# A change to a kernel

A Trainium2 kernel in raw Bass. Each change is traced through the code before it is run; then its result is given, and at the end why.

## The inputs

From the reference program:

~~~python
kernel_name = 'mk_adaln_d2_jaxref_r8_079e14'
~~~

The reference program's inputs, by name, type and shape:

~~~text
L0_attn_x: float32 [16, 512, 128]
L0_attn_A: float32 [128, 16, 16]
L0_attn_Bp: float32 [128, 16]
L0_attn_Cp: float32 [128, 16]
L0_attn_Dp: float32 [128]
L0_attn_Wg: float32 [128, 128]
L0_attn_bg: float32 [128]
L0_attn_gamma: float32 [128]
L0_attn_beta: float32 [128]
L0_ffn_gate_w: float32 [128, 8]
L0_ffn_gate_b: float32 [8]
L0_ffn_expert_w: float32 [8, 128, 128]
L0_ffn_expert_b: float32 [8, 128]
L0_c: float32 [16, 128]
L0_wmod: float32 [128, 768]
L1_attn_Wq: float32 [128, 128]
L1_attn_bq: float32 [128]
L1_attn_Wk: float32 [128, 128]
L1_attn_bk: float32 [128]
L1_attn_Wv: float32 [128, 128]
L1_attn_bv: float32 [128]
L1_attn_Wo: float32 [128, 128]
L1_attn_bo: float32 [128]
L1_ffn_norm_scale: float32 [128]
L1_ffn_gate_w: float32 [128, 8]
L1_ffn_gate_b: float32 [8]
L1_ffn_mlp1_w: float32 [8, 128, 512]
L1_ffn_mlp1_b: float32 [8, 512]
L1_ffn_mlp2_w: float32 [8, 256, 128]
L1_ffn_mlp2_b: float32 [8, 128]
L1_c: float32 [16, 128]
L1_wmod: float32 [128, 768]
~~~

## The kernel

This version passes the check below. Parts that the changes do not touch are left out, as marked.

~~~python
from contextlib import ExitStack
import concourse.bass as bass
from concourse import mybir
from concourse.alu_op_type import AluOpType as ALU
F32 = mybir.dt.float32
BF16 = mybir.dt.bfloat16
I32 = mybir.dt.int32
U32 = mybir.dt.uint32
ACT = mybir.ActivationFunctionType
AX = mybir.AxisListType
P = 128
D = 128
C = 4
N = 16
R = 8
G = D // R
H = 16
HD = D // H
E = 8
I2 = 512
U = 4
EPS = 1e-5
LEVELS = 7
NOWHERE = 1e6
CON = {}
# ... lines 26 to 29 left out
def build(nc, a, out):
    B = a["x"].shape[0]
    NI = B // U
    TILES = B * C
    rows_dram = nc.dram_tensor("rows_dram", [B, len(ROWS) * D], F32).ap()
    taps_dram = nc.dram_tensor("taps_dram", [D, 2 * P], F32)
    ctx = ExitStack()
    names_used = []
    with ctx:
        def sb(name, shape, dt=F32, scope=ctx):
            names_used.append(name)
            return scope.enter_context(nc.sbuf_tensor(f"{name}_{len(names_used)}", shape, dt))
        phase_sems = []
        passed = nc.alloc_semaphore(name="passed")
        def sem(name):
            phase_sems.append(nc.alloc_semaphore(name=name))
            return phase_sems[-1]
        def hold(eng, semaphore, value, i=None):
# ... lines 48 to 56 left out
        ps = ctx.enter_context(nc.psum_tensor("ps", [P, 8, 512], F32))
        con = sb("con", [P, CON_W])
        def k(name, parts=P):
            at, width = CON[name]
            return con[0:parts, at:at + width]
# ... lines 62 to 64 left out
        x_tok = sb("x_tok", [P, TILES, D])
# ... lines 66 to 69 left out
        states_of = sb("states_of", [P, G, 3, P], scope=ssm)
        TO_STATE, CARRY, TO_OUT = range(3)
        toep = [sb(f"toep{u}", [P, R, P], scope=ssm) for u in range(U)]
# ... lines 73 to 84 stand in the diff
            a_in = sb("a_in", [P, 2, G, N], scope=sc)
            a1t = sb("a1t", [P, G, Q], scope=sc)
            odd = sb("odd", [P, QR], scope=sc)
# ... lines 88 to 94 stand in the diff
            wmod = sb("wmod", [P, 2, 6 * D], scope=sc)
            vecs = sb("vecs", [B, 2, D], scope=sc)
# ... lines 97 to 100 left out
            NT1 = U * C
            st = sb("st", [P, TILES, 6], scope=sc)
            mv = sb("mv", [P, TILES, 2], scope=sc)
            rstd = sb("rstd", [P, TILES], scope=sc)
            shift = sb("shift", [P, TILES], scope=sc)
            nrm = [sb(f"nrm{j}", [P, C, D], scope=sc) for j in range(NB)]
            h_t = [sb(f"h_t{u}", [P, C * P], scope=sc) for u in range(U)]
            wmod_room = wmod[:, :, :].rearrange("p l d -> p (l d)")
            sig = [wmod_room[:, u * C * P:(u + 1) * C * P] for u in range(3)] + [sb("sig3", [P, C * P], scope=sc)[:, :]]
            s_x = [sem(f"s_x{j}") for j in range(NI)]
            s_con = sem("s_con")
            s_zero = sem("s_zero")
            s_a = sem("s_a")
            s_c = sem("s_c")
            s_wm = sem("s_wm")
            s_par = sem("s_par")
            s_bc = sem("s_bc")
            s_odd = sem("s_odd")
# ... lines 119 to 125 left out
            s_seed = sem("s_seed")
            s_sqt = sem("s_sqt")
            s_sqtc = sem("s_sqtc")
            s_a1 = sem("s_a1")
            s_cbd = sem("s_cbd")
            s_sqc = sem("s_sqc")
# ... lines 132 to 136 left out
            s_tout = sem("s_tout")
            s_t0 = sem("s_first_toep")
            s_st = sem("p1_stats")
            s_mv = sem("p1_mean_var")
            s_ve = sem("p1_var_eps")
# ... lines 142 to 148 stand in the diff
            s_gs = sem("p1_gate")
# ... lines 150 to 160 stand in the diff
                def _(sp):
                    sp.dma_start(con[:, :], a["con"]).then_inc(s_con, 16)
                    with nc.allow_non_contiguous_dma(reason="small state matrices"):
                        sp.dma_start(a_in[:, 0, :, :], a["A"].rearrange("r n g m -> (r n) g m")).then_inc(s_a, 16)
                    sp.dma_start(ccol[:, :], a["C_col"]).then_inc(s_bc, 16)
# ... lines 166 to 193 stand in the diff
                    sp.wait_ge(s_t0, U * 16)
                @block.gpsimd
                def _(pool):
                    nc.gpsimd.memset(cbd[:, :, :], 0.0).then_inc(s_zero, 1)
                    nc.gpsimd.memset(dcol[:, :], 0.0).then_inc(s_zero, 1)
                    nc.gpsimd.memset(taps[:, :, 0:P], 0.0).then_inc(s_zero, 1)
                    nc.gpsimd.memset(states_of[:, :, CARRY, :], 0.0).then_inc(s_zero, 1)
                    def roots(i):
                        ts = slice(i * NT1, (i + 1) * NT1)
                        pool.wait_ge(s_mv, i + 1)
# ... lines 204 to 222 stand in the diff
                    def statistics(many):
                        for t in range(seen[0], seen[0] + many):
                            if t % NT1 == 0:
                                dve.wait_ge(s_x[t // NT1], 16)
                            last = nc.vector.bn_stats(st[:, t, :], x_tok[:, t, :])
                        last.then_inc(s_st, many)
                        dve.wait_ge(s_st, seen[0] + many)
                        for t in range(seen[0], seen[0] + many):
                            last = nc.vector.bn_aggr(mv[:, t, :], st[:, t, :])
# ... lines 232 to 237 stand in the diff
                                                sig[b % U].rearrange("p (c t) -> p c t", c=C), ALU.mult).then_inc(s_xr, 1)
                    def put(b):
                        dve.wait_ge(s_xt, b + 1)
                        dst = xg[:, :, b * C:(b + 1) * C]
                        nc.vector.tensor_copy(dst.rearrange("p d c -> p c d"), ps[:, BACK1 + b % 2, :].rearrange("p (c d) -> p c d", c=C)).then_inc(s_w, 1)
                    gates = [(ga0[:, :], sign[0:B, 0:D]), (rowv[:, 4, :], sign[0:B, D:2 * D]),
                             (mod_t[:, GB0, :], sign[:, 2 * D:2 * D + B]), (mod_t[:, GA1, :], sign[:, 2 * D + B:2 * D + 2 * B])]
# ... lines 245 to 251 stand in the diff
                            return
                        dve.wait_ge(s_dv, n)
# ... lines 254 to 271 left out
                    nc.vector.tensor_reduce(odd[:, :], k("group_of").rearrange("p (j q) -> p q j", q=QR), AX.X, ALU.add).then_inc(s_odd, 1)
                    dve.wait_ge(s_odd, 1)
                    dve.wait_ge(s_bc, 2 * 16)
# ... lines 275 to 291 stand in the diff
                            if lv < LEVELS - 1:
                                nc.vector.tensor_copy(power_t[:, gs, m:2 * m + Q], squared(q, 1)[:, :, 0:m + Q]).then_inc(s_sqtc, 1)
# ... lines 294 to 318 stand in the diff
                        if b < B:
                            keep(b)
                        if b == 0:
                            dve.wait_ge(s_fin, 1)
                            nc.vector.tensor_copy(taps[:, :, P:2 * P], ps[:, FIN, :].rearrange("p (g m) -> p g m", m=P)).then_inc(s_tapc, 1)
# ... lines 324 to 329 stand in the diff
                def _(act):
                    with nc.allow_non_contiguous_dma(reason="small state matrices"):
                        act.dma_start(a_in[:, 1, :, :], a["A_t"].rearrange("r n g m -> (r n) g m")).then_inc(s_a, 16)
                    act.wait_ge(s_c, 16)
                    nc.scalar.activation(sg_t[:, :, :], c_t[:, :, :], ACT.Sigmoid).then_inc(s_sig, 1)
                    def modulation():
                        act.wait_ge(s_modT, 1)
                        for j in range(8):
                            last = nc.scalar.activation(mod_t[:, j, :], ps[:, 6, 16 * j:16 * j + B], ACT.Copy,
# ... lines 339 to 341 left out
                        nc.scalar.activation(ga0[:, :], ps[0:B, 7, 0:D], ACT.Copy)
# ... lines 343 to 360 stand in the diff
                                nc.scalar.activation(power[:, gs, m:2 * m + Q], squared(q, 0)[:, :, 0:m + Q], ACT.Copy).then_inc(s_sqc, 1)
# ... lines 362 to 372 stand in the diff
                            act.wait_ge(s_xr, b - U + 1)
# ... lines 374 to 431 stand in the diff
                            last = nc.tensor.transpose(ps[:, TURN + b % 2, c * P:(c + 1) * P], nrm[b % NB][:, c, :], ident)
                        last.then_inc(s_nt, 1)
                    def gate(b):
# ... lines 435 to 437 left out
                        nc.tensor.matmul(ps[:, GATE + b % 2, :], wg[:, :], h_t[b % U][:, :], start=True, stop=True).then_inc(s_gm, 1)
                    def back(b):
# ... lines 440 to 442 left out
                        for c in range(C):
                            last = nc.tensor.transpose(ps[:, BACK1 + b % 2, c * P:(c + 1) * P], nrm[b % NB][:, c, :], ident)
                        last.then_inc(s_xt, 1)
                    def final(n):
                        bank = FIN + n % 2
# ... lines 448 to 473 stand in the diff
                    for b in range(B + 1):
                        if b + 1 < B:
                            turned(b + 1)
                        if b < B:
# ... lines 478 to 487 stand in the diff
            carry = [sb(f"carry{u}", [P, R, TS], scope=sc) for u in range(U)]
            s_toep = [sem(f"p2_toep{u}") for u in range(U)]
# ... lines 490 to 502 left out
            class Group:
# ... lines 504 to 516 left out
                def channels(self, v, first=0, many=R):
                    at = (self.i * U + v) * R + first
# ... lines 519 to 616 left out
        with ExitStack() as sc:
# ... lines 618 to 625 left out
            which = sb("which", [K3, 2], scope=sc)
# ... lines 627 to 677 left out
                    def load(w):
                        src = rows_dram[w:w + 1, 0:2 * D]
                        sp.dma_start(rows[w % W][:, :, :], src.rearrange("o (j d) -> (o j) d", d=D).partition_broadcast(P)).then_inc(s_rows[w % W], 16)
# ... lines 681 to 830 left out
                    def statistics(w):
                        for c in range(C):
                            last = nc.vector.bn_stats(halves[:, c, :], features_of(w * C + c))
                        last.then_inc(s["y_sum"], 1)
                        done(dve, "y_sum", w)
                        for c in range(C):
                            last = nc.vector.bn_aggr(moments[:, w * C + c, :], halves[:, c, :])
                        last.then_inc(s["y_sq"], 1)
                        done(dve, "y_sq", w)
# ... lines 840 to 1000 left out
        VE = HD + 1
        PAY = D + 4
        S = 2
        SP = S * P
# ... lines 1005 to 1022 left out
        first = sb("first", [P, E])
# ... lines 1024 to 1035 left out
        with ExitStack() as sc:
# ... lines 1037 to 1052 left out
            which = sb("which", [3, 2], scope=sc)
# ... lines 1054 to 1058 left out
            mv = [sb(f"mv{j}", [P, C, 2], scope=sc) for j in range(2)]
# ... lines 1060 to 1066 left out
            qk = [sb(f"qk{j}", [P, 2, C * P], scope=sc) for j in range(2)]
            ex = sb("ex", [P, 2, C * P], scope=sc)
            lg = sb("lg", [P, 2, C * P], scope=sc)
            v1 = [sb(f"v1{j}", [P, C, VE, H], scope=sc) for j in range(2)]
# ... lines 1071 to 1074 left out
            skv = [sb(f"skv{j}", [P, C - 1, VE, H], scope=sc) for j in range(2)]
# ... lines 1076 to 1113 left out
            NUM = 4
            Q_PS, K_PS, V_PS = 5, 6, 7
            DEN, X_TURN, STATE = 5, 5, 5
            WO, SPREAD, PAY_TURN, RANK = 6, 6, 6, 6
            BACK, K1, LOGIT = 7, 7, 7
            GROUPS = P // (2 * H)
# ... lines 1120 to 1130 left out
            gs = [nrm0[v][:, :, :].rearrange("p c d -> p (c d)").rearrange("p (f t) -> p f t", f=2) for v in range(2)]
# ... lines 1132 to 1135 left out
            Q = 8
# ... lines 1137 to 1150 left out
            class Tiles:
# ... lines 1152 to 1170 left out
                def at(self, v, many=1):
# ... lines 1172 to 1174 left out
                def packed(self, ahead=0):
                    i = self.i + ahead
                    at = slice(i, i + 1) if isinstance(i, int) else bass.ds(i, 1)
# ... lines 1178 to 1191 left out
            def tile(w, c):
                return x_tok[:, w * C + c, :]
            def seq(w):
                return x_tok[:, w * C:(w + 1) * C, :]
            def of_tile(ap, w, c):
                return ap[:, w * C + c:w * C + c + 1]
# ... lines 1198 to 1204 stand in the diff
                    sp.dma_start(bkf[:, :], a["bqkv"][D:QK].partition_broadcast(3)).then_inc(s["first"], 16)
                    sp.dma_start(wqkv[:, :], a["Wqkv_t"]).then_inc(s["first"], 16)
                    sp.dma_start(b2f, a["b2"].rearrange("e d -> (e d)").partition_broadcast(3)).then_inc(m["bias"], 16)
                    with nc.allow_non_contiguous_dma(reason="one number per partition"):
                        sp.dma_start(bq[:, :], a["bqkv"][0:D].rearrange("(p o) -> p o", o=1)).then_inc(s["first"], 16)
                        by_slot = a["bqkv"][QK:3 * D].rearrange("(h e) -> h e", e=HD)
                        for e in range(HD):
                            sp.dma_start(bv[e * H:(e + 1) * H, :], by_slot[:, e:e + 1]).then_inc(s["slots"], 16)
                        sp.dma_start(ns[:, :], a["ns"].rearrange("(p o) -> p o", o=1)).then_inc(s["weights"], 16)
                    wo_by_slot = a["Wo_t"].rearrange("(h e) d -> h e d", e=HD)
                    for e in range(HD):
                        sp.dma_start(wo[e * H:(e + 1) * H, :], wo_by_slot[:, e, :]).then_inc(s["slots"], 16)
# ... lines 1217 to 1219 left out
                    def load(w):
                        sp.dma_start(rows[w % W][:, :, :], rows_dram[w:w + 1, 2 * D:5 * D].rearrange("o (j d) -> (o j) d", d=D).partition_broadcast(P)).then_inc(
                            s_rows[w % W], 16)
# ... lines 1223 to 1247 left out
                    def body(t, steps):
                        for v in steps:
                            at = t.row(v)
# ... lines 1251 to 1270 left out
                def _(pool):
# ... lines 1272 to 1274 left out
                    nc.gpsimd.tensor_copy(low_heads[:, 0:H], k("head_of"))
                    nc.gpsimd.tensor_copy(high_heads[:, H:2 * H], k("head_of"))
                    for c in range(C):
                        at = 2 * H * (c - 1) if c else H
# ... lines 1279 to 1289 left out
                    def send(w, i):
                        if exists(w):
# ... lines 1292 to 1295 left out
                            t, slot = i // 2, i % 2
# ... lines 1297 to 1326 left out
                def _(act):
# ... lines 1328 to 1442 left out
                    def feat(w):
                        if exists(w):
# ... lines 1445 to 1448 left out
                            nc.scalar.activation(f_t[w % 2][:, :], ps[:, X_TURN, :], ACT.Identity, bias=mod_t[:, SA1, w:w + 1],
                                                 scale=mod_t[:, CA1, w:w + 1]).then_inc(s["feat"], 1)
# ... lines 1451 to 1521 left out
                    def body(t, steps):
                        first = isinstance(t.i, int) and t.i == 0
# ... lines 1524 to 1551 left out
                def _(dve):
# ... lines 1553 to 1572 left out
                    for j in range(2):
# ... lines 1574 to 1577 left out
                        nc.vector.tensor_tensor(b2f[:, :], b2f[:, :], b2r[:, :], ALU.subtract).then_inc(m["split"], 1)
# ... lines 1579 to 1587 left out
                    nc.vector.tensor_copy(earlier[:, :], k("before"))
                    nc.vector.memset(eps[:, :], EPS)
                    nc.vector.memset(restart[:, :, 0:1], 0.0)
                    nc.vector.memset(restart[:, :, 1:C + 1], 1.0)
# ... lines 1592 to 1598 stand in the diff
                        need(dve, "fold", 1)
                        nc.vector.scalar_tensor_tensor(mod_t[:, GA_BO, :], mod_t[:, GA1, :], bvo[:, :], mod_t[:, GA_BO, :], ALU.mult, ALU.add).then_inc(s["folded"], 1)
                    def divided(w):
                        if exists(w):
# ... lines 1603 to 1605 left out
                            nc.vector.tensor_tensor(g_t[:, :], ps[:, NUM, :], rb[:, :], ALU.mult).then_inc(s["att"], 1)
                    def weighted(w, c):
                        if exists(w):
                            g = w * C + c
                            need(dve, "tri", g + 1)
                            need(dve, "qk", w + 1)
                            need(dve, "red", g - 1)
                            q_in = qk[w % 2][:, 0, c * P:(c + 1) * P].unsqueeze(1).to_broadcast([P, HD, P])
# ... lines 1614 to 1623 left out
                    def corrected(w):
                        if exists(w):
# ... lines 1626 to 1628 left out
                            nc.vector.tensor_tensor(qk[w % 2][:, :, :], qk[w % 2][:, :, :], ex[:, :, :], ALU.subtract).then_inc(s["sub"], 1)
                    def softplus(w):
                        if exists(w):
                            need(dve, "sub", w + 1)
                            need(dve, "ln", w + 1)
                            nc.vector.tensor_tensor(qk[w % 2][:, :, :], qk[w % 2][:, :, :], lg[:, :, :], ALU.add).then_inc(s["qk"], 1)
                    def first_cum(w):
                        if exists(w):
                            need(dve, "k1", w + 1)
                            need(dve, "den", w)
                            nc.vector.tensor_tensor(qd[:, :], ps[:, K1, :], qk[w % 2][:, 0, :], ALU.mult).then_inc(s["qd"], 1)
                    def states(w):
                        if exists(w):
                            if w == 0:
                                folded()
# ... lines 1644 to 1651 stand in the diff
                            for c in range(1, C - 1):
                                need(dve, "skv", (C - 2) * w + c - 1)
                                nc.vector.tensor_tensor(skv[w % 2][:, c, :, :], skv[w % 2][:, c, :, :], skv[w % 2][:, c - 1, :, :], ALU.add).then_inc(s["skv"], 1)
# ... lines 1655 to 1854 left out
                    def body(t, steps):
                        for v in steps:
                            if t.exists(v):
                                bank = 2 + 2 * (v % 2)
# ... lines 1859 to 1889 left out
                def _(pe):
# ... lines 1891 to 1936 left out
                    def sums(w, c):
                        if exists(w):
# ... lines 1939 to 1941 left out
                            for e in range(HD):
                                last = nc.tensor.matmul(cum(g)[:, e, :], kv[g % KB][:, e, :], k("upto"), start=True, stop=True)
                            last.then_inc(s["tri"], 1)
                    def reduced(w, c):
                        if exists(w):
                            g = w * C + c
                            if c == 0:
                                need(pe, "folded", 1)
# ... lines 1950 to 1959 stand in the diff
                                    last = nc.tensor.matmul(ps[2 * H * j:2 * H * (j + 1), NUM, c * P:(c + 1) * P], chosen_heads[:, :], qc[g % 2][:, 2 * j + half, :],
                                                            start=(c == 0 and half == 0), stop=(half == 1))
                            last.then_inc(s["red"], 1)
                    def turned(w):
                        if exists(w):
# ... lines 1965 to 1968 left out
                            need(pe, "ds", issued["states"])
# ... lines 1970 to 2055 left out
                    def states(w):
                        if exists(w):
                            if w == 0:
                                pe.wait_ge(s["weights"], 3 * 16)
                                pe.wait_ge(s["slots"], 2 * HD * 16)
                                pe.wait_ge(s["heads"], 1)
                                pe.wait_ge(s["init"], 3)
                                nc.tensor.matmul(ps[:, NUM, 0:1], wo[:, :], bv[:, :], start=True, stop=True).then_inc(s["fold_ps"], 1)
                            need(pe, "abs_q", issued["queries"])
                            need(pe, "relu_q", issued["queries"])
                            need(pe, "rden", issued["denominators"])
                            need(pe, "feat", issued["turned"])
                            need(pe, "ds", issued["states"])
                            issued["states"] += 1
# ... lines 2070 to 2079 stand in the diff
                            if w == 0:
                                pe.wait_ge(s["init"], 3)
# ... lines 2082 to 2117 left out
                    for n in range(B + 6):
                        logits_back(n - 6)
                        turned(n)
# ... lines 2121 to 2129 stand in the diff
                        first_cum(n - 1)
# ... lines 2131 to 2156 left out
                    def body(t, steps):
                        packed = before = None
                        for v in steps:
# ... lines 2160 to 2162 left out
                            if t.exists(v):
                                bank = 2 + 2 * (v % 2)
# ... lines 2165 to 2191 left out
def constants():
    import numpy as np
    q = np.arange(P)
    parts = dict(
        ident=np.eye(P),
        upto=q[:, None] <= q[None],
        before=q[:, None] < q[None],
        ones=np.ones((P, P)),
        group_of=q[:, None] // N == np.arange(R)[None],
        head_of=q[:, None] // HD == np.arange(H)[None],
# ... lines 2202 to 2244 left out
~~~

## The check

Each version is built for the chip and then run in the instruction-level simulator with its race detector on. The run must end, and the outputs must be finite and agree with the reference within bounds. A version can fail by a data race, a semaphore race, a deadlock, NaN or inf, wrong values, a read of memory that it has not written, or a refusal by the build. The simulator fills memory that was never written with NaN and refuses most reads of bytes that still belong to an earlier tile.

## Change 1, to the kernel above

~~~diff
--- before.py
+++ after.py
@@ -73,12 +73,14 @@
         wg = sb("wg", [P, D], scope=ssm)
         bg = sb("bg", [P, 1], scope=ssm)
         with ExitStack() as sc:
-            QR = 2
+            QR = 4
             Q = QR * N
-            QUADS = P // Q
-            GQ = G // QUADS
+            HALVES = P // Q
+            FOURS = 4
+            GQ = G // FOURS
+            TQ = P // FOURS
             NB = 8
-            SLOTS = QUADS * LEVELS
+            SLOTS = FOURS * LEVELS
             power = sb("power", [P, G, P + Q], scope=sc)
             power_t = sb("power_t", [P, G, P + Q], scope=sc)
             wout, vin = power[:, :, 0:P], power_t[:, :, 0:P]
@@ -88,7 +90,7 @@
             bcol = sb("bcol", [P, G], scope=sc)
             ccol = sb("ccol", [P, G], scope=sc)
             dcol = sb("dcol", [P, GQ], scope=sc)
-            cbd = sb("cbd", [P, G, Q], scope=sc)
+            cbd = sb("cbd", [P, G, TQ], scope=sc)
             taps = sb("taps", [P, GQ, 2 * P], scope=sc)
             c_t = sb("c_t", [P, 2, B], scope=sc)
             sg_t = sb("sg_t", [P, 2, B], scope=sc)
@@ -142,7 +144,7 @@
             s_rs = sem("p1_rstd")
             s_sh = sem("p1_shift")
             s_n = sem("p1_normed")
-            s_np = sem("p1_normed_pool")
+            s_nd = sem("p1_normed_dve")
             s_nt = sem("p1_transposed")
             s_h = sem("p1_modulated")
             s_gm = sem("p1_gate_product")
@@ -150,11 +152,12 @@
             s_xr = sem("p1_gated")
             s_xt = sem("p1_back")
             s_w = sem("p1_written")
-            BY_ACT = 2
             TURN, GATE, BACK1, FIN = 0, 2, 4, 6
+            EARLY = 3
+            by_act = [C] * EARLY + [1 if b < 12 else 2 for b in range(EARLY, B)]
             def squared(q, which):
                 return ps[:, 2 * q + which, :].rearrange("p (g n) -> p g n", g=GQ)
-            def of_quad(j):
+            def of_half(j):
                 return slice(j * Q, (j + 1) * Q)
             with nc.Block() as block:
                 @block.sync
@@ -166,28 +169,28 @@
                     sp.dma_start(bcol[:, :], a["B_col"]).then_inc(s_bc, 16)
                     sp.dma_start(c_t[:, :, :], a["c_t"]).then_inc(s_c, 16)
                     sp.dma_start(wmod[:, :, :], a["wmod"]).then_inc(s_wm, 16)
-                    def load(j):
-                        h0 = slice(j * U, (j + 1) * U)
-                        sp.dma_start(x_tok[:, j * NT1:(j + 1) * NT1, :], a["x"][h0].rearrange("b (c p) d -> p (b c) d", p=P)).then_inc(s_x[j], 16)
-                    load(0)
+                    def load(b):
+                        sp.dma_start(x_tok[:, b * C:(b + 1) * C, :], a["x"][b].rearrange("(c p) d -> p c d", p=P)).then_inc(s_x[b // U], 16)
+                    for b in range(U):
+                        load(b)
                     sp.dma_start(wg[:, :], a["Wg_t"]).then_inc(s_par, 16)
                     sp.dma_start(bg[:, :], a["bg"]).then_inc(s_par, 16)
                     sp.dma_start(bo[:, :], a["bo"]).then_inc(s_par, 16)
                     for j, name in enumerate(("gamma", "beta")):
                         sp.dma_start(vecs[:, j, :], a[name].partition_broadcast(B)).then_inc(s_par, 16)
-                    load(1)
                     sp.wait_ge(s_zero, 2)
                     with nc.allow_non_contiguous_dma(reason="one number per channel"):
-                        for j in range(QUADS):
-                            sp.dma_start(dcol[j * Q:j * Q + R, :], a["D_col"].rearrange("r (g j) -> j r g", j=QUADS)[j]).then_inc(s_par, 16)
-                    for j in range(2, NI):
-                        load(j)
+                        for j in range(FOURS):
+                            sp.dma_start(dcol[j * TQ:j * TQ + R, :], a["D_col"].rearrange("r (g j) -> j r g", j=FOURS)[j]).then_inc(s_par, 16)
+                    for b in range(U, B):
+                        sp.wait_ge(s_sqt, 2 * (b - U) + 2)
+                        load(b)
                     sp.wait_ge(s_rows, 1)
                     sp.dma_start(rows_dram, rowv[:, :, :].rearrange("b j d -> b (j d)")).then_inc(s_rout, 16)
                     sp.wait_ge(s_tap, 1)
-                    for j in range(QUADS):
-                        sp.dma_start(taps_dram.ap().rearrange("(g j r) t -> j r g t", j=QUADS, r=R)[j], taps[j * Q:j * Q + R, :, :]).then_inc(s_tout, 16)
-                    sp.wait_ge(s_tout, QUADS * 16)
+                    for j in range(FOURS):
+                        sp.dma_start(taps_dram.ap().rearrange("(g j r) t -> j r g t", j=FOURS, r=R)[j], taps[j * TQ:j * TQ + R, :, :]).then_inc(s_tout, 16)
+                    sp.wait_ge(s_tout, FOURS * 16)
                     for u in range(U):
                         sp.dma_start(toep[u][:, :, :], bass.AP(taps_dram, u * (R * 2 * P) + 1, [[1, P], [2 * P, R], [1, P]])).then_inc(s_t0, 16)
                     sp.wait_ge(s_rout, 16)
@@ -204,19 +207,9 @@
                         nc.gpsimd.tensor_scalar(rstd[:, ts], mv[:, ts, 1], EPS, None, ALU.add).then_inc(s_ve, 1)
                         pool.wait_ge(s_ve, i + 1)
                         nc.gpsimd.tensor_tensor(rstd[:, ts], rstd[:, ts], k("minus_half"), ALU.pow).then_inc(s_rs, 1)
-                        pool.wait_ge(s_rs, i + 1)
-                    def norm(b):
-                        if b >= NB:
-                            pool.wait_ge(s_xt, b - NB + 1)
-                        for c in range(C):
-                            t = b * C + c
-                            last = nc.gpsimd.tensor_scalar(nrm[b % NB][:, c, :], x_tok[:, t, :], mv[:, t, 0:1], rstd[:, t:t + 1], ALU.subtract, ALU.mult)
-                        last.then_inc(s_np, 1)
                     pool.wait_ge(s_con, 16)
                     for i in range(NI):
                         roots(i)
-                        for b in range(max(i * U, BY_ACT), (i + 1) * U):
-                            norm(b)
                 @block.vector
                 def _(dve):
                     seen = [0]
@@ -232,6 +225,18 @@
                             if t % NT1 == NT1 - 1:
                                 last.then_inc(s_mv, 1)
                         seen[0] += many
+                    def shifts(i):
+                        ts = slice(i * NT1, (i + 1) * NT1)
+                        dve.wait_ge(s_rs, i + 1)
+                        nc.vector.scalar_tensor_tensor(shift[:, ts], mv[:, ts, 0], -1.0, rstd[:, ts], ALU.mult, ALU.mult).then_inc(s_sh, 1)
+                    def norm(b):
+                        dve.wait_ge(s_rs, b // U + 1)
+                        if b >= NB:
+                            dve.wait_ge(s_xt, b - NB + 1)
+                        for c in range(by_act[b], C):
+                            t = b * C + c
+                            last = nc.vector.tensor_scalar(nrm[b % NB][:, c, :], x_tok[:, t, :], mv[:, t, 0:1], rstd[:, t:t + 1], ALU.subtract, ALU.mult)
+                        last.then_inc(s_nd, 1)
                     def keep(b):
                         dve.wait_ge(s_gs, b + 1)
                         nc.vector.tensor_tensor(nrm[b % NB][:, :, ::-1], h_t[b % U][:, :].rearrange("p (c t) -> p c t", c=C),
@@ -245,7 +250,7 @@
                     def gate_step(n):
                         if n == 0:
                             dve.wait_ge(s_modv, 2)
-                            dve.wait_ge(s_par, (5 + QUADS) * 16)
+                            dve.wait_ge(s_par, (5 + FOURS) * 16)
                             for g, sg in gates:
                                 last = nc.vector.tensor_scalar(sg, g, 0.0, 2.0, ALU.is_ge, ALU.mult)
                             last.then_inc(s_dv, 1)
@@ -275,17 +280,16 @@
                     nc.vector.tensor_copy(power[:, :, 0:1], ccol[:, :].unsqueeze(2))
                     nc.vector.tensor_copy(power_t[:, :, 0:1], bcol[:, :].unsqueeze(2))
                     dve.wait_ge(s_a, 2 * 16)
-                    for which, dst in enumerate((power, power_t)):
-                        for q in range(QR):
-                            last = nc.vector.tensor_scalar(dst[:, :, 1 + q * N:1 + (q + 1) * N], a_in[:, which, :, :], odd[:, q:q + 1], None, ALU.mult)
+                    for q in range(QR):
+                        last = nc.vector.tensor_scalar(power[:, :, 1 + q * N:1 + (q + 1) * N], a_in[:, 0, :, :], odd[:, q:q + 1], None, ALU.mult)
                     last.then_inc(s_seed, 1)
                     dve.wait_ge(s_sig, 1)
                     nc.vector.tensor_tensor(sg_t[:, :, :], c_t[:, :, :], sg_t[:, :, :], ALU.mult).then_inc(s_silu, 1)
                     for lv in range(LEVELS):
                         m = 1 << lv
-                        for q in range(QUADS):
-                            slot = QUADS * lv + q
-                            if slot == 2 * QUADS:
+                        for q in range(FOURS):
+                            slot = FOURS * lv + q
+                            if slot == 2 * FOURS:
                                 statistics(8)
                             gs = slice(GQ * q, GQ * (q + 1))
                             dve.wait_ge(s_sqt, slot + 1)
@@ -294,25 +298,23 @@
                             else:
                                 nc.vector.tensor_copy(power_t[:, gs, m:2 * m], squared(q, 1)[:, :, 0:m])
                                 dve.wait_ge(s_zero, 4)
-                                for j in range(2, QUADS):
-                                    last = nc.vector.tensor_copy(states_of[of_quad(j), gs, CARRY, of_quad(j)], squared(q, 1)[of_quad(j), :, m:m + Q])
-                                last.then_inc(s_sqtc, 1)
+                                nc.vector.tensor_copy(states_of[of_half(1), gs, CARRY, of_half(1)], squared(q, 1)[of_half(1), :, m:m + Q]).then_inc(s_sqtc, 1)
                             if 12 <= slot < 17:
                                 gate_step(slot - 12)
                             if slot == 17:
                                 dve.wait_ge(s_zero, 1)
                                 nc.vector.tensor_tensor(cbd[:, :, 0:R], ccol[:, :].unsqueeze(2).to_broadcast([P, G, R]),
                                                         k("group_of").unsqueeze(1).to_broadcast([P, G, R]), ALU.mult).then_inc(s_cbd, 1)
-                            if slot == 18:
-                                for q1 in range(QR):
-                                    last = nc.vector.tensor_scalar(a1t[:, :, q1 * N:(q1 + 1) * N], a_in[:, 1, :, :], odd[:, q1:q1 + 1], None, ALU.mult)
-                                last.then_inc(s_a1, 1)
-                            if slot == 19:
-                                dve.wait_ge(s_rs, 1)
-                                ts = slice(0, BY_ACT * C)
-                                nc.vector.scalar_tensor_tensor(shift[:, ts], mv[:, ts, 0], -1.0, rstd[:, ts], ALU.mult, ALU.mult).then_inc(s_sh, 1)
-                            if slot >= 2 * QUADS:
-                                statistics(2 if slot < 20 else 1)
+                            if 18 <= slot < 18 + QR:
+                                q1 = slot - 18
+                                nc.vector.tensor_scalar(a1t[:, :, q1 * N:(q1 + 1) * N], a_in[:, 1, :, :], odd[:, q1:q1 + 1], None, ALU.mult).then_inc(s_a1, 1)
+                            if slot == 16:
+                                shifts(0)
+                            if slot == 25:
+                                shifts(1)
+                            if slot >= 2 * FOURS:
+                                statistics(2)
+                    norm(EARLY)
                     for b in range(B + 1):
                         if b >= 1:
                             put(b - 1)
@@ -324,6 +326,12 @@
                             dve.wait_ge(s_tapc, 1)
                             dve.wait_ge(s_zero, 3)
                             nc.vector.scalar_tensor_tensor(taps[:, :, P:P + 1], taps[:, :, P:P + 1], 1.0, dcol[:, :].unsqueeze(2), ALU.add, ALU.add).then_inc(s_tap, 1)
+                        if b == 2:
+                            shifts(2)
+                        if b == 7:
+                            shifts(3)
+                        if b + EARLY + 1 < B:
+                            norm(b + EARLY + 1)
                         if seen[0] < TILES:
                             statistics(min(3, TILES - seen[0]))
                 @block.scalar
@@ -343,18 +351,25 @@
                         nc.scalar.activation(rowv[:, 3, :], ps[0:B, 7, D:2 * D], ACT.Copy)
                         nc.scalar.activation(rowv[:, 2, :], ps[0:B, 7, 2 * D:3 * D], ACT.Copy, bias=1.0)
                         nc.scalar.activation(rowv[:, 4, :], ps[0:B, 7, 3 * D:4 * D], ACT.Copy).then_inc(s_modv, 1)
-                    def norm(b):
-                        act.wait_ge(s_sh, 1)
-                        for c in range(C):
+                    act.wait_ge(s_odd, 1)
+                    act.wait_ge(s_a, 2 * 16)
+                    for q in range(QR):
+                        last = nc.scalar.activation(power_t[:, :, 1 + q * N:1 + (q + 1) * N], a_in[:, 1, :, :], ACT.Copy, scale=odd[:, q:q + 1])
+                    last.then_inc(s_seed, 1)
+                    def norm(b, first, many):
+                        act.wait_ge(s_sh, b // U + 1)
+                        if b >= NB:
+                            act.wait_ge(s_xt, b - NB + 1)
+                        for c in range(first, first + many):
                             t = b * C + c
                             last = nc.scalar.activation(nrm[b % NB][:, c, :], x_tok[:, t, :], ACT.Identity, bias=shift[:, t:t + 1], scale=rstd[:, t:t + 1])
-                        last.then_inc(s_n, 1)
+                        last.then_inc(s_n, many)
                     for lv in range(LEVELS):
                         m = 1 << lv
                         if lv == 2:
                             modulation()
-                        for q in range(QUADS):
-                            slot = QUADS * lv + q
+                        for q in range(FOURS):
+                            slot = FOURS * lv + q
                             gs = slice(GQ * q, GQ * (q + 1))
                             act.wait_ge(s_sqt, slot + 1)
                             if lv < LEVELS - 1:
@@ -362,11 +377,9 @@
                             else:
                                 nc.scalar.activation(power[:, gs, m:2 * m], squared(q, 0)[:, :, 0:m], ACT.Copy)
                                 act.wait_ge(s_zero, 4)
-                                for j in range(2):
-                                    last = nc.scalar.activation(states_of[of_quad(j), gs, CARRY, of_quad(j)], squared(q, 0)[of_quad(j), :, m:m + Q], ACT.Copy)
-                                last.then_inc(s_sqc, 1)
-                            if slot in (20, 22):
-                                norm((slot - 20) // 2)
+                                nc.scalar.activation(states_of[of_half(0), gs, CARRY, of_half(0)], squared(q, 0)[of_half(0), :, m:m + Q], ACT.Copy).then_inc(s_sqc, 1)
+                            if slot >= SLOTS - EARLY * C:
+                                norm((slot - SLOTS) // C + EARLY, slot % C, 1)
                     def modulated(b):
                         act.wait_ge(s_nt, b + 1)
                         if b >= U:
@@ -374,58 +387,59 @@
                         nc.scalar.activation(h_t[b % U][:, :], ps[:, TURN + b % 2, :], ACT.Identity,
                                              bias=mod_t[:, SA0, b:b + 1], scale=mod_t[:, CA0, b:b + 1]).then_inc(s_h, 1)
                     modulated(0)
+                    norm(EARLY, 0, by_act[EARLY])
                     for b in range(B):
                         if b + 1 < B:
                             modulated(b + 1)
                         act.wait_ge(s_gm, b + 1)
                         nc.scalar.activation(sig[b % U], ps[:, GATE + b % 2, :], ACT.Sigmoid, bias=bg[:, :]).then_inc(s_gs, 1)
-                        if 1 <= b <= 2 * QUADS:
-                            q, which = (b - 1) % QUADS, (TO_STATE, TO_OUT)[(b - 1) // QUADS]
+                        if 1 <= b <= 2 * FOURS:
+                            q, which = (b - 1) % FOURS, (TO_STATE, TO_OUT)[(b - 1) // FOURS]
                             act.wait_ge(s_fin, b + 1)
                             nc.scalar.activation(states_of[:, GQ * q:GQ * (q + 1), which, :],
                                                  ps[:, FIN + b % 2, :].rearrange("p (g m) -> p g m", m=P), ACT.Copy).then_inc(s_fc, 1)
+                        if b + EARLY + 1 < B:
+                            norm(b + EARLY + 1, 0, by_act[b + EARLY + 1])
                 @block.tensor
                 def _(pe):
                     def modulation():
                         pe.wait_ge(s_silu, 1)
                         pe.wait_ge(s_wm, 16)
-                        pe.wait_ge(s_sqc, 2 * QUADS)
-                        pe.wait_ge(s_sqtc, 2 * QUADS)
+                        pe.wait_ge(s_sqc, 2 * FOURS)
+                        pe.wait_ge(s_sqtc, 2 * FOURS)
                         for j, (l, part) in enumerate(((0, 0), (0, 1), (0, 3), (0, 4), (0, 5), (1, 0), (1, 1), (1, 2))):
                             last = nc.tensor.matmul(ps[:, 6, 16 * j:16 * j + B], wmod[:, l, part * D:(part + 1) * D],
                                                     sg_t[:, l, :], start=True, stop=True)
                         last.then_inc(s_modT, 1)
                         nc.tensor.matmul(ps[0:B, 7, 0:D], sg_t[:, 0, :], wmod[:, 0, 2 * D:3 * D], start=True, stop=True)
                         nc.tensor.matmul(ps[0:B, 7, D:4 * D], sg_t[:, 1, :], wmod[:, 1, 3 * D:6 * D], start=True, stop=True).then_inc(s_mod, 1)
-                    pe.wait_ge(s_seed, 1)
+                    pe.wait_ge(s_seed, 2)
                     for lv in range(LEVELS):
                         m = 1 << lv
                         if lv == 2:
                             modulation()
-                        for q in range(QUADS):
-                            slot = QUADS * lv + q
+                        for q in range(FOURS):
+                            slot = FOURS * lv + q
                             if lv:
-                                pe.wait_ge(s_sqc, slot - QUADS + 1)
-                                pe.wait_ge(s_sqtc, slot - QUADS + 1)
-                            if lv == 2 and q == QUADS - 1:
+                                pe.wait_ge(s_sqc, slot - FOURS + 1)
+                                pe.wait_ge(s_sqtc, slot - FOURS + 1)
+                            if lv == 2 and q == FOURS - 1:
                                 pe.wait_ge(s_modv, 2)
                             for which, (left, right) in enumerate(((power_t, power), (power, power_t))):
                                 for n in range(GQ):
                                     g = GQ * q + n
-                                    for j in range(QUADS):
-                                        width = m if lv == LEVELS - 1 and which != j // 2 else m + Q
-                                        if which and width > m and lv == LEVELS - 1:
-                                            nc.tensor.matmul(ps[of_quad(j), 2 * q + 1, n * P + m:n * P + m + Q], power_t[of_quad(j), g, m:m + Q],
-                                                             power[of_quad(j), g, m:m + Q], start=True, stop=True)
-                                            width = m
-                                        last = nc.tensor.matmul(ps[of_quad(j), 2 * q + which, n * P:n * P + width], left[of_quad(j), g, m:m + Q],
-                                                                right[of_quad(j), g, 0:width], start=True, stop=True)
+                                    for j in range(HALVES):
+                                        width = m + Q if lv < LEVELS - 1 or which == j == 0 else m
+                                        if which and j and lv == LEVELS - 1:
+                                            nc.tensor.matmul(ps[of_half(j), 2 * q + 1, n * P + m:n * P + m + Q], power_t[of_half(j), g, m:m + Q],
+                                                             power[of_half(j), g, m:m + Q], start=True, stop=True)
+                                        last = nc.tensor.matmul(ps[of_half(j), 2 * q + which, n * P:n * P + width], left[of_half(j), g, m:m + Q],
+                                                                right[of_half(j), g, 0:width], start=True, stop=True)
                             last.then_inc(s_sqt, 1)
                     def turned(b):
-                        if b < BY_ACT:
-                            pe.wait_ge(s_n, b + 1)
-                        else:
-                            pe.wait_ge(s_np, b - BY_ACT + 1)
+                        pe.wait_ge(s_n, sum(by_act[:b + 1]))
+                        if b >= EARLY:
+                            pe.wait_ge(s_nd, b - EARLY + 1)
                         if b >= 2:
                             pe.wait_ge(s_h, b - 1)
                         for c in range(C):
@@ -448,26 +462,26 @@
                         if n == 0:
                             pe.wait_ge(s_cbd, 1)
                             for g in range(G):
-                                last = nc.tensor.matmul(ps[of_quad(g % QUADS), bank, g // QUADS * P:(g // QUADS + 1) * P], cbd[:, g, :], vin[:, g, :],
+                                last = nc.tensor.matmul(ps[TQ * (g % FOURS):TQ * (g % FOURS + 1), bank, g // FOURS * P:(g // FOURS + 1) * P], cbd[:, g, :], vin[:, g, :],
                                                         start=True, stop=True)
                         else:
                             if n == 2:
                                 pe.wait_ge(s_tapc, 1)
                             if n > 2:
                                 pe.wait_ge(s_fc, n - 2)
-                            q = (n - 1) % QUADS
-                            if n > QUADS:
-                                pe.wait_ge(s_a1, 1)
+                            q = (n - 1) % FOURS
+                            if n > FOURS:
+                                pe.wait_ge(s_a1, QR)
                             for at in range(GQ):
                                 g = GQ * q + at
-                                if n <= QUADS:
+                                if n <= FOURS:
                                     last = nc.tensor.transpose(ps[:, bank, at * P:(at + 1) * P], vin[:, g, :], ident)
                                 else:
-                                    for j in range(QUADS):
-                                        last = nc.tensor.matmul(ps[of_quad(j), bank, at * P:(at + 1) * P], a1t[of_quad(j), g, :], wout[of_quad(j), g, :],
+                                    for j in range(HALVES):
+                                        last = nc.tensor.matmul(ps[of_half(j), bank, at * P:(at + 1) * P], a1t[of_half(j), g, :], wout[of_half(j), g, :],
                                                                 start=True, stop=True)
                         last.then_inc(s_fin, 1)
-                    pe.wait_ge(s_par, (5 + QUADS) * 16)
+                    pe.wait_ge(s_par, (5 + FOURS) * 16)
                     pe.wait_ge(s_sqc, SLOTS)
                     pe.wait_ge(s_sqtc, SLOTS)
                     turned(0)
@@ -478,10 +492,13 @@
                             gate(b)
                         if b >= 1:
                             back(b - 1)
-                        if b <= 2 * QUADS:
+                        if b <= 2 * FOURS:
                             final(b)
         with ExitStack() as sc:
             TS = B * C
+            QR = 2
+            Q = QR * N
+            QUADS = P // Q
             odd = sb("odd", [P, QR], scope=sc)
             ends = [sb(f"ends{u}", [P, TS], scope=sc) for u in range(U)]
             endm = [sb(f"endm{u}", [P, TS], scope=sc) for u in range(U)]
@@ -1198,7 +1215,7 @@
             def cum(g):
                 return ps[:, 2 * (g % 2):2 * (g % 2) + 2, :].rearrange("p b (e t) -> p (b e) t", t=P)
             def state_ps():
-                return ps[:, STATE, 0:(C - 1) * VE * (H // GROUPS)].rearrange("p (e h) -> p e h", h=H // GROUPS)
+                return ps[:, STATE, 0:(C - 1) * VE * H].rearrange("p (c e h) -> p c e h", c=C - 1, e=VE)
             with nc.Block() as block:
                 @block.sync
                 def _(sp):
@@ -1592,7 +1609,7 @@
                     nc.vector.memset(taken[0][:, :, 0:1], 0.0)
                     nc.vector.tensor_scalar(slot0[:, :], k("iota"), float(CAP), None, ALU.mult).then_inc(s["init"], 1)
                     dve.wait_ge(s["init"], 3)
-                    mask = k("head_of").rearrange("p (j h) -> p j h", j=GROUPS).unsqueeze(1).to_broadcast([P, (C - 1) * VE, GROUPS, H // GROUPS])
+                    mask = k("head_of").unsqueeze(1).unsqueeze(1).to_broadcast([P, C - 1, VE, H])
                     def folded():
                         need(dve, "fold_ps", 1)
                         nc.vector.tensor_copy(bvo[:, :], ps[:, NUM, 0:1]).then_inc(s["fold"], 1)
@@ -1644,8 +1661,7 @@
                             need(dve, "st_ps", w + 1)
                             need(dve, "red", C * (w - 1))
                             need(dve, "den", w - 1)
-                            nc.vector.tensor_tensor(skv[w % 2][:, :, :, :].rearrange("p c e (j h) -> p (c e) j h", j=GROUPS),
-                                                    state_ps().unsqueeze(2).to_broadcast([P, (C - 1) * VE, GROUPS, H // GROUPS]), mask, ALU.mult).then_inc(s["ds"], 1)
+                            nc.vector.tensor_tensor(skv[w % 2][:, :, :, :], state_ps(), mask, ALU.mult).then_inc(s["ds"], 1)
                     def prefixes(w):
                         if exists(w):
                             need(dve, "ds", w + 1)
@@ -1950,10 +1966,8 @@
                                 need(pe, "att", w)
                             else:
                                 need(pe, "skv", (C - 2) * (w + 1))
-                                for j in range(GROUPS):
-                                    nc.tensor.matmul(ps[2 * H * j:2 * H * (j + 1), NUM, c * P:(c + 1) * P],
-                                                     skv[w % 2][:, c - 1, 2 * j:2 * j + 2, :].rearrange("p e h -> p (e h)"),
-                                                     qk[w % 2][:, 0, c * P:(c + 1) * P], start=True, stop=False)
+                                nc.tensor.matmul(ps[:, NUM, c * P:(c + 1) * P], skv[w % 2][:, c - 1, 0:HD, :].rearrange("p e h -> p (e h)"),
+                                                 qk[w % 2][:, 0, c * P:(c + 1) * P], start=True, stop=False)
                             need(pe, "qc", g + 1)
                             for half, chosen_heads in enumerate((low_heads, high_heads)):
                                 for j in range(GROUPS):
@@ -2070,10 +2084,8 @@
                             need(pe, "v", w + 1)
                             need(pe, "qk", w + 1)
                             for c in range(C - 1):
-                                for j in range(GROUPS):
-                                    at = 2 * H * j
-                                    last = nc.tensor.matmul(state_ps()[at:at + 2 * H, c * VE:(c + 1) * VE, :], qk[w % 2][:, 1, c * D + at:c * D + at + 2 * H],
-                                                            v1[w % 2][:, c, :, H // GROUPS * j:H // GROUPS * (j + 1)], start=True, stop=True)
+                                last = nc.tensor.matmul(state_ps()[:, c, :, :].rearrange("p e h -> p (e h)"), qk[w % 2][:, 1, c * D:(c + 1) * D],
+                                                        v1[w % 2][:, c, :, :].rearrange("p e h -> p (e h)"), start=True, stop=True)
                             last.then_inc(s["st_ps"], 1)
                     def ranks(w):
                         if exists(w):
@@ -2121,9 +2133,9 @@
                         sums(n - 2, 2)
                         reduced(n - 2, 0)
                         reduced(n - 2, 1)
-                        states(n - 1)
                         back(n - 3)
                         spread(n - 2)
+                        states(n - 1)
                         ranks(n - 6)
                         sums(n - 2, 3)
                         turn_pay(n - 5)
~~~

### Trace

1. Hunks in order.
   - QR 2→4, so Q=64, HALVES=2, FOURS=4, GQ=4, TQ=32. `power` and `power_t` widen to 192 columns per group.
   - `cbd` takes TQ, so its size is unchanged.
   - `s_np` becomes `s_nd`. `EARLY`, `by_act` and `of_half` are added; `BY_ACT` and `of_quad` go.
   - SP: x is loaded per batch, each load `.then_inc(s_x[b // U], 16)`. The dcol and taps DMAs are by FOURS. Late loads wait on `s_sqt`.
   - Pool loses `norm`.
   - DVE gains `shifts` and `norm`, and seeds `power` only.
   - DVE squaring loop: CARRY by half, `s_a1` over four slots, statistics by 2.
   - DVE main loop: `shifts(2)`, `shifts(3)`, `norm(b + EARLY + 1)`.
   - ACT seeds `power_t` and norms part of each batch.
   - PE: squares 64-wide blocks, new waits on `s_seed`, `s_n`, `s_nd`, and `final` by halves.
   - Phase 2 redefines QR, Q, QUADS.
   - Phase 3: `state_ps` is full width, the mask is [P,3,9,16], NUM gets one matmul per tile, and `states(n - 1)` moves after `spread`.

2. Shapes of the squaring. Level 5: m=32 and width m+Q=96 ≤ 128, written to `power[:, gs, 32:128]`. Level 6: m=64 and m+Q=128, which fills exactly one group of `squared`. Reads reach column 128 of 192. `odd` sums group_of over j, so odd[p,q]=1 when the 16-row block index mod 4 is q; the seed is block diagonal inside each 64-row half. At the last level (which=0, j=0) is 128 wide. For which=1, j=1 an extra matmul puts columns 64:128 in bank 2q+1. ACT reads half 0 of bank 2q, and DVE reads half 1 of bank 2q+1; both regions are written. This closes.

3. Tile positions. Does a row tile at 64 collide with the one at 0? Half 0 writes partitions 0-63 and half 1 writes 64-127, which are different quadrants. The Trainium skill's PSUM page puts collisions per bank × quadrant. Closed.

4. Seeding. DVE writes `power[:, :, 0:1]`, `power_t[:, :, 0:1]` and `power` columns 1:65, then increments `s_seed`. ACT waits `s_odd` 1 and `s_a` 32, writes `power_t` 1:65, and increments. `pe.wait_ge(s_seed, 2)` needs both. The ACT and DVE bytes are disjoint. Closed by that wait.

5. `s_a1` rises at slots 18, 19, 20 and 21 to 4, and PE waits QR=4 in `final(n)` for n>4. Closed.

6. SP loads. The first four trips are b=0,1,2,3, with no wait between them, and each adds 16 to `s_x[0]`, which ends at 64. The next are b=4..7 on `s_x[1]`, after `s_sqt` 2,4,6,8. A middle trip b=8 waits for 10, and the last, b=15, waits for 24 ≤ 28. There is no deadlock from `s_sqt`. Who waits on `s_x`? The only printed wait is in `statistics`, which the diff does not touch (the offset is -7 both before and after it): `if t % NT1 == 0: dve.wait_ge(s_x[t // NT1], 16)`. NT1=16 tiles is four batches. Before the change one DMA carried all four and 16 was the total. Now 16 is a quarter of 64.

7. Following that by hand. At slot 8 `statistics(8)` starts with t=0, waits for `s_x[0] >= 16`, then runs `bn_stats(st[:, t, :], x_tok[:, t, :])` for t=0..7. Tiles 4-7 belong to batch 1, whose DMA is not covered by 16. Slots 8-11 read t=8..15, batches 2 and 3, with no further wait. Even t=0 is not safe. Each DMA adds its 16 as separate engine completions, and four DMAs of 256 KiB may be in flight together, so partial increments of batches 0..3 can sum to 16. The Trainium skill's DMA page says two DMAs in flight sharing one semaphore let the wait pass before the first has fully landed, and that the same queue does not order completion.

8. Does another path order these loads? `s_x[0]` loads precede `dma_start(wg...)` on SP and the dcol DMAs, whose `s_par` is awaited by DVE at slot 12 in `gate_step(0)`, after slot 8. `s_sqt` comes from PE, which does not depend on x. For `s_x[1]` the wait occurs at t=16 in slot 12; loads 4..7 carry no order between their completions. `s_x[2]` (t=32, slot 20) and `s_x[3]` (t=48, main loop) have the same shape. Nothing printed closes this.

9. Statistics counts with B=16: 8 at slot 8, plus 2 for each of slots 8..27, gives 48. The main loop adds 3 five times, then 1, reaching 64 at b=5. `shifts(0)` at slot 16 has 24 seen, `shifts(1)` at slot 25 has 42, `shifts(2)` has at least 48, and `shifts(3)` at b=7 has 64. `roots(i)` can therefore always run. No deadlock here.

10. Norm split. ACT in slots 16..27 does batches 0-2 a tile at a time, so `s_n` reaches 12. Batch 3 adds 1, giving 13. `turned(3)` waits for sum(by_act[:4])=13 and `s_nd` 1. In step b=4 `norm(8)` waits for `s_xt` 1, from `back(0)` in PE's trip 1. The buffers `nrm[0]` and `nrm[8 % 8]` are ordered by it. Closed.

11. Space. `power` and `power_t` add 4096 B together, `a1t` 2048 B and `odd` 8 B. The other buffers are left out, so no total can be formed. Uses of `of_quad` in phase 2 would sit in left-out lines.

12. Phase 3. `state_ps` is 3·9·16=432 floats, inside one bank. Each matmul writes 144 columns. The mask keeps h = head of d. The NUM matmul takes 8·16=128 stationary columns in e-then-h order, as the former pairs of slots did. Its start=True clears bits of finished columns only, and the low/high head matmuls at c≥1 use start=False onto its columns. The move of `states` depends on waits in `back` and `spread`, which are left out.

13. Weighing. The certain fault is the wait of 16 on semaphores that four unordered DMAs now raise to 64. It is met first at DVE's slot 8. The wait itself comes before the uncovered read, and it can be met by different increments, so a semaphore race is the forecast first report. The unordered `bn_stats` read of batch 1 against its DMA is the same fault seen as a data race, and is the second candidate.

Verdict before the run: it fails with a semaphore race (chance of passing: 4 in 100).

### Result

The version failed with a semaphore race.

~~~text
SemaphoreRace: DVE (I-165) waits for semaphore $101 s_x0 >= 16, which can be met by SP (I-58) (incremented it to 16) and also by SP (I-61) (incremented it to 64): on hardware the wait may pass after either.
~~~

## Trying a fix

Steps 6 and 7 found this fault: DVE's I-165 is the `s_x0 >= 16` wait in `statistics`; SP's I-58 and I-61 are the loads raising that count to 16 and 64. The wait must require all four loads, `U * 16`; no other printed wait reads `s_x`.

~~~diff
--- before.py
+++ after.py
@@ -217,5 +217,5 @@
                         for t in range(seen[0], seen[0] + many):
                             if t % NT1 == 0:
-                                dve.wait_ge(s_x[t // NT1], 16)
+                                dve.wait_ge(s_x[t // NT1], U * 16)
                             last = nc.vector.bn_stats(st[:, t, :], x_tok[:, t, :])
                         last.then_inc(s_st, many)
~~~

Each semaphore ends at 64, so only all four completions meet the wait, and every tile of that group has landed. No deadlock follows: tile 16 is met at slot 12 and needs load 7, which waits for `s_sqt` 8; tile 32 at slot 20 needs 16; tile 48 needs 24 of 28. The remaining risk is a second fault hidden behind this one, likely in phase 3, where `states` moved among left-out waits. Chance of passing: 80 in 100.

The patched version passed the check.

The run confirms the forecast: no deadlock and no second fault appeared, in phase 3 either, where the forecast guessed at left-out waits. The patched version was not run on a chip. The patch cures the fault and keeps the per-batch loads. It opens no new overlap: `bn_stats` on a group's first batch still waits for all four, as before the change. The pass does not prove each other hunk alone.

## Why change 1 failed

The deciding rule is that, when nothing orders the DMAs that raise one semaphore, it tells that any of them has landed only at their full sum. The Trainium skill's DMA page gives its ground: completions of two DMAs in flight can together fill a count before the first has landed. Before the change, one DMA per semaphore carried all four batches, so 16 was its full total. On hardware, `bn_stats` could read bytes of `x_tok` before their load has landed; this was not run.

The trace in hindsight. The forecast was right, and steps 6 and 7 decided it.

Step 8 is false in "`s_sqt` comes from PE, which does not depend on x". At slot 12 PE waits for `s_sqtc` 9, and DVE gives that increment in slot 8 only after `statistics(8)` has waited on `s_x[0]`. That chain comes after the faulty wait, so it does not protect it. Step 1 is false in that ACT "norms part of each batch": `by_act` gives ACT all four tiles of batches 0 to 2, as step 10 has it.

The data race named in step 13 is the same fault, and the patched version does not have it. Its pass also bears out, in the simulator and with waits of 64, step 6's claim that the `s_sqt` waits cause no deadlock. Steps 11 and 12 partly rested on left-out lines.

To carry over. When one DMA is split into several that increment the same semaphore, recount every wait on it. If the loads that a wait does not count are ordered neither after that wait nor after the loads that it counts, the wait must ask for the full sum of all the loads on that semaphore, here `U * 16`, or each load needs a semaphore of its own.
